# A change to a kernel

A Trainium2 kernel in raw Bass. Each change is traced through the code before it is run; then its result is given, and at the end why.

## The inputs

From the reference program:

~~~python
kernel_name = 'mk_decoder_postln_d2_seqx_r8_329c3f'
~~~

The reference program's inputs, by name, type and shape:

~~~text
x: float32 [32, 128, 128]
ctx_1024: float32 [32, 120, 128]
mask_1x1xSxS2_fk1: float32 [1, 1, 128, 120]
mask_Bx1xSxS2_ff0: float32 [32, 1, 128, 120]
L0_attn_Wq: float32 [128, 128]
L0_attn_Wk: float32 [128, 128]
L0_attn_Wv: float32 [128, 128]
L0_attn_Wc: float32 [128, 128]
L0_attn_terrace_mix: float32 [64]
L0_attn_index_decays: float32 [16, 64]
L0_attn_mega_decays: float32 [16]
L0_xattn_Wq: float32 [128, 128]
L0_xattn_bq: float32 [128]
L0_xattn_Wk: float32 [128, 128]
L0_xattn_bk: float32 [128]
L0_xattn_Wv: float32 [128, 128]
L0_xattn_bv: float32 [128]
L0_xattn_Wo: float32 [128, 128]
L0_xattn_bo: float32 [128]
L0_ffn_router_w: float32 [128, 8]
L0_ffn_w1: float32 [8, 128, 352]
L0_ffn_v1: float32 [8, 128, 352]
L0_ffn_w2: float32 [8, 352, 128]
L0_ffn_bias: float32 [128]
L1_attn_w_qkv: float32 [384, 128]
L1_attn_w_conv1: float32 [128]
L1_xattn_wq: float32 [128, 16, 8]
L1_xattn_wk: float32 [128, 16, 8]
L1_xattn_wv: float32 [128, 16, 8]
L1_xattn_wo: float32 [16, 8, 128]
L1_ffn_weight: float8_e4m3fn [128, 128]
L1_ffn_weight_scale: float32 []
L1_ffn_bias: float32 [128]
~~~

## The kernel

This version passes the check below. Parts that the changes do not touch are left out, as marked.

~~~python
from contextlib import ExitStack
import numpy as np
import concourse.bass as bass
from concourse import mybir
ALU = mybir.AluOpType
ACT = mybir.ActivationFunctionType
AX = mybir.AxisListType
F32 = mybir.dt.float32
F16 = mybir.dt.float16
I32 = mybir.dt.int32
U8 = mybir.dt.uint8
NSEQ, S, D, S2 = 32, 128, 128, 120
H, DH, SEG = 16, 8, 64
NB = 4
NG = NSEQ // NB
NJ, NQ = 4, 4
TERM = 32
NE, FF = 8, 352
CH = [(e, q, min(128, FF - 128 * q)) for e in range(NE) for q in range(3)]
POSITIONS = [("A", 0), ("A", 1), ("A", 2), ("A", 3), ("E", 0), ("E", 1), ("B", 0), ("E", 2), ("B", 1), ("E", 3),
             ("B", 2), ("B", 3)]
# ... lines 22 to 28 stand in the diff
    CHUNKS_AT[_at] = _c
assert len(CHUNKS_AT) == len(CH)
AGENT_PE = {(0, 2): (1,), (0, 3): (2,), (1, 0): (3,), (1, 1): (4,), (1, 3): (5,), (2, 0): (6,), (2, 1): (7,),
            (2, 2): (8,), (3, 0): (9,), (3, 1): (10,), (3, 2): (11,)}
AGENT_DVE = {(0, 3): (2,), (1, 0): (3,), (1, 1): (4,), (1, 2): ("softmax c",), (1, 3): (5,), (2, 0): (6,),
             (2, 1): (7,), (2, 2): (8,), (2, 3): ("softmax n",), (3, 0): (9,), (3, 1): (10,), (3, 2): (11,)}
# ... lines 35 to 41 stand in the diff
        return
    eng.wait_ge(sem, value)
def turn_of(i):
    if not isinstance(i, int):
        return True, True, STEPS * i - 2 * NB, 4
    ab, e = 0 <= i < NG, E_LATE <= i < NG + E_LATE
# ... lines 48 to 55 stand in the diff
    if not here[st]:
# ... lines 57 to 62 stand in the diff
    return [i - late if 0 <= i - late < NG else None for late in (1, 2, 3)]
def program(eng, step):
    for i in range(3):
        for p in range(STEPS):
            step(i, p)
    with eng.Fori(3, NG) as i:
        for p in range(STEPS):
            step(i, p)
    for i in range(NG, LAST + 1):
        for p in range(STEPS if i < LAST else TAIL):
            step(i, p)
def decoder(nc, x_d, ctx_d, mask0_d, mask1_d, w_d, bias_d, terrace_d, decay_d, mega_d, rw_d, w1_d, v1_d,
            w2_d, conv_d, w8_d, wscale_d, ident_d, causal_d, block_d, lower_d, out_d):
    with ExitStack() as ctx:
        def sb(name, shape, dt=F32):
            return ctx.enter_context(nc.sbuf_tensor(name, shape, dt))
        def ps(name):
            return ctx.enter_context(nc.psum_tensor(name, [128, 512], F32))
        def sem(name):
            return ctx.enter_context(nc.semaphore(name))
        pS = [ps("pS0"), ps("pS1")]
        pT = ps("pT")
# ... lines 85 to 87 left out
        ident = sb("ident", [128, 128])
        ident16 = sb("ident16", [128, 128], F16)
        causal = sb("causal", [128, 128])
        block_diag = sb("block_diag", [128, 128])
        lower = sb("lower", [128, NE * NE + NE])
# ... lines 93 to 95 left out
        mask0 = sb("mask0", [128, S2])
        mix = sb("mix", [128, 4])
        decay = sb("decay", [SEG, H])
        mega = sb("mega", [SEG, H])
        rw = sb("rw", [128, NE])
        w1h, w1l = sb("w1h", [128, NE, FF], F16), sb("w1l", [128, NE, FF], F16)
        v1h, v1l = sb("v1h", [128, NE, FF], F16), sb("v1l", [128, NE, FF], F16)
        w2 = sb("w2", [128, NE, 3, 128])
        conv = sb("conv", [128, 1])
        u_col = sb("u_col", [128, 1])
        w8raw = sb("w8raw", [128, 128], U8)
# ... lines 107 to 109 left out
        wscale = sb("wscale", [128, 1])
# ... lines 111 to 125 left out
        qT32 = sb("qT32", [128, DEEP, SEG])
        v32 = sb("v32", [128, DEEP, 128])
        vh = sb("vh", [128, DEEP, H, DH + 1], F16)
        vl = sb("vl", [128, DEEP, H, DH + 1], F16)
# ... lines 130 to 139 stand in the diff
        carry_w = sb("carry_w", [SEG, H])
        carry_h = sb("carry_h", [SEG, H], F16)
        carry_l = sb("carry_l", [SEG, H], F16)
        yo = sb("yo", [128, 2, 128])
        pcs = sb("pcs", [SEG, H])
        vp = sb("vp", [SEG, 128])
# ... lines 146 to 154 left out
        gT32 = sb("gT32", [128, NB, 128])
        gTh, gTl = sb("gTh", [128, NB * 128], F16), sb("gTl", [128, NB * 128], F16)
# ... lines 157 to 165 stand in the diff
        gmv = {s: sb(f"gmv{s}", [128, NB, 2]) for s in "CDF"}
        gve = {s: sb(f"gve{s}", [128, NB]) for s in "CDF"}
# ... lines 168 to 171 left out
        dstat = sb("dstat", [NB, 4])
        fq = sb("fq", [128, 3, NB, 128])
# ... lines 174 to 179 stand in the diff
        s_xT, s_xT_ev = sem("s_xT"), sem("s_xT_ev")
        s_proj, s_proj_ev, s_qT_ev = sem("s_proj"), sem("s_proj_ev"), sem("s_qT_ev")
        s_hi, s_split, s_vhi, s_vsplit = sem("s_hi"), sem("s_split"), sem("s_vhi"), sem("s_vsplit")
        s_splitT, s_splitT_ev = sem("s_splitT"), sem("s_splitT_ev")
        s_score, s_max, s_shift, s_exp = (sem(n) for n in ("s_score", "s_max", "s_shift", "s_exp"))
        s_PT, s_PTh, s_PTl, s_pv = sem("s_PT"), sem("s_PTh"), sem("s_PTl"), sem("s_pv")
        s_pch, s_pcl = sem("s_pch"), sem("s_pcl")
        s_rz, s_rzt, s_yo = sem("s_rz"), sem("s_rzt"), sem("s_yo")
        s_rl, s_rlh, s_rll, s_pcs, s_vp, s_kv, s_kvm, s_lin, s_lin_ev = (sem(n) for n in (
            "s_rl", "s_rlh", "s_rll", "s_pcs", "s_vp", "s_kv", "s_kvm", "s_lin", "s_lin_ev"))
        s_y = sem("s_y")
        s_yT, s_yT_ev, s_proj_out = sem("s_yT"), sem("s_yT_ev"), sem("s_proj_out")
        s_res, s_resb, s_st, s_mv, s_ve, s_rstd = (sem(n) for n in ("s_res", "s_resb", "s_st", "s_mv", "s_ve", "s_rstd"))
        s_ln = {"A": sem("s_lnA"), "B": sem("s_lnB"), "E": sem("s_lnE")}
        s_gT, s_gT_ev, s_gTl = sem("s_gT"), sem("s_gT_ev"), sem("s_gTl")
        s_rt, s_rt_dve, s_rt_exp = sem("s_rt"), sem("s_rt_dve"), sem("s_rt_exp")
        s_gate, s_val, s_gelu, s_h, s_y2, s_yw, s_acc = (sem(n) for n in (
            "s_gate", "s_val", "s_gelu", "s_h", "s_y2", "s_yw", "s_acc"))
        s_gst, s_gmv, s_gve, s_grs, s_gln = ({s: sem(f"s_{n}{s}") for s in "CDF"}
                                             for n in ("gst", "gmv", "gve", "grs", "gln"))
        s_dpe, s_ddve, s_dact = sem("s_dpe"), sem("s_ddve"), sem("s_dact")
        s_fpe, s_fdve, s_fact = sem("s_fpe"), sem("s_fdve"), sem("s_fact")
        block = ctx.enter_context(nc.Block())
        def mw(st):
            return S if st == "A" else S2
# ... lines 205 to 208 left out
        DPE, DDVE, DACT = 11, 18, 4
        FDVE = 13
        @block.sync
        def _(sp):
            def load_x(n):
                reach(sp, s_ln["A"], NB * n)
                sp.dma_start(x0[:], x_d[bass.ds(n * NB, NB)].rearrange("b t d -> t b d")).then_inc(s_x, 16)
            def load_ctxB(n):
                reach(sp, s_ln["B"], NB * n)
                sp.dma_start(ctxB[0:S2], ctx_d[bass.ds(n * NB, NB)].rearrange("b t d -> t b d")).then_inc(s_ctxB, 16)
            def load_E(n):
                reach(sp, s_ln["E"], NB * n)
                sp.dma_start(ctxE[0:S2], ctx_d[bass.ds(n * NB, NB)].rearrange("b t d -> t b d")).then_inc(s_ctxE, 16)
                sp.dma_start(mask1[:], mask1_d[bass.ds(n * NB, NB)].rearrange("b o t m -> t (b o) m")).then_inc(s_mask1, 16)
# ... lines 223 to 269 stand in the diff
                if st == "A":
                    pe.wait_ge(s_x, (n + 1) * 16)
                elif st == "B":
                    pe.wait_ge(s_ln["A"], n * NB + (b + 1))
                    pe.wait_ge(s_ctxB, (n + 1) * 16)
                else:
                    pe.wait_ge(s_gln["D"], n * NB + (b + 1))
                    pe.wait_ge(s_ctxE, (n + 1) * 16)
                reach(pe, s_splitT_ev, k)
                last = pe.transpose(pM[:, 0:128], x_of[st][:, b, :], ident[:])
                if st != "A":
                    last = pe.transpose(pM[:, 128:256], (ctxB if st == "B" else ctxE)[:, b, :], ident[:])
                last.then_inc(s_xT, 1)
# ... lines 283 to 308 left out
            def scores(slot, j):
                st, b, n, k, u = slot
                if j == 0:
                    pe.wait_ge(s_splitT_ev, k + 1)
                reach(pe, s_max, 4 * k + (j - 1))
                r0 = TERM * j
                for g in range(NQ):
                    last = pe.matmul(pS[j % 2][:, 128 * g:128 * g + mw(st)], splitT[r0:r0 + 24, u % 2, 0, g, :],
                                     splitT[r0:r0 + 24, u % 2, 1, g, 0:mw(st)], start=True, stop=True)
                last.then_inc(s_score, 1)
            def probs_T(slot, j):
                st, b, n, k, u = slot
                pe.wait_ge(s_exp, 4 * k + (j + 1))
                reach(pe, s_PTl, 4 * k + j)
                for g in range(NQ):
                    last = pe.transpose(pT[0:mw(st), 128 * g:128 * g + 128], P[:, u % PBUF, j, g, 0:mw(st)], ident[:])
                last.then_inc(s_PT, 1)
            def values(slot):
                st, b, n, k, u = slot
                pe.wait_ge(s_PTl, 4 * k + 4)
                pe.wait_ge(s_vsplit, k + 1)
# ... lines 330 to 336 stand in the diff
                last.then_inc(s_pv, 1)
            def back_pcs(slot):
                st, b, n, k, u = slot
                if st != "A":
                    return
                pe.wait_ge(s_rll, n * NB + (b + 1))
                pe.wait_ge(s_pcl, n * NB + (b + 1))
                pe.wait_ge(s_yo, k + 1)
                for h in range(H):
                    x = NQ * (h % NJ) + h // NJ
                    hi, lo = (t[:, b % 2, x:x + 2, :].rearrange("p x c -> p (x c)") for t in (pch, pcl))
# ... lines 348 to 351 left out
            def back_kv(slot):
# ... lines 353 to 357 left out
                pe.matmul(pO[SEG:128, 128:128 + H], ones[0:SEG, 0:SEG], pcs[:], start=True, stop=True).then_inc(s_kv, 1)
            def back_lin(slot):
# ... lines 360 to 363 left out
                pe.matmul(pO[SEG:128, 0:128], qT32[:, u % DEEP, :], kvm[:], start=True, stop=True).then_inc(s_lin, 1)
            def back_yT(slot):
                st, b, n, k, u = slot
                pe.wait_ge(s_yo, k + 1)
                if st == "A":
                    pe.wait_ge(s_y, n * NB + (b + 1))
                pe.transpose(pO[:, 0:128], yo[:, u % 2, :], ident[:]).then_inc(s_yT, 1)
            def back_out(slot):
                st, b, n, k, u = slot
                pe.wait_ge(s_yT_ev, k + 1)
                pe.matmul(pO[:, 0:128], yT[:], w[:, wbase[st] + WO, :], start=True, stop=True).then_inc(s_proj_out, 1)
            def ffn_xT(n):
                pe.wait_ge(s_ln["B"], NB * (n + 1))
                for b in range(NB):
                    last = pe.transpose(pA[:, 128 * b:128 * b + 128], xb[:, b, :], ident[:])
# ... lines 379 to 384 stand in the diff
            def ffn_out(n, c):
                e, q, m = CH[c]
                pe.wait_ge(s_h, n * len(CH) + (c + 1))
                if q == 0:
                    if e == 0:
                        pe.wait_ge(s_rt_dve, RTD * n + 1)
                    else:
                        pe.wait_ge(s_yw, NE * n + e)
                for b in range(NB):
                    last = pe.matmul(pY[:, 128 * b:128 * b + 128], Hh[0:m, c % 2, 128 * b:128 * b + 128],
# ... lines 395 to 397 left out
            def ffn_chunk(n, c):
                e, q, m = CH[c]
                for bank, hi, lo, done, free in ((pA, w1h, w1l, s_gate, s_gelu), (pB, v1h, v1l, s_val, s_h)):
                    if c == 0:
                        pe.wait_ge(s_gT_ev, 2 * n + 2)
# ... lines 403 to 408 stand in the diff
                    pe.matmul(bank[0:m, :], hi[:, e, fs], gTh[:], start=True, stop=False)
                    pe.matmul(bank[0:m, :], hi[:, e, fs], gTl[:], start=False, stop=False)
                    pe.matmul(bank[0:m, :], lo[:, e, fs], gTh[:], start=False, stop=True).then_inc(done, 1)
                if c >= 1:
                    ffn_out(n, c - 1)
            def agent(n, part):
# ... lines 415 to 420 left out
                if part == 1:
                    pe.wait_ge(s_gln["C"], NB * (n + 1))
                    for b in range(NB):
# ... lines 424 to 431 stand in the diff
                    pe.wait_ge(s_ddve, DDVE * n + needs[part])
                if part == 2:
                    each(col, lambda b: dT[:, b, :], lambda b: u_col[:])
                elif part == 3:
                    each(col, lambda b: xc[:, b, :], lambda b: dcol[:, 0, b:b + 1])
                elif part == 4:
                    pe.matmul(pY[0:NB, 0:128], dcol[:, 1, :], w[:, 13, :], start=True, stop=True).then_inc(s_dpe, 1)
                elif part == 5:
                    pe.matmul(pY[:, 0:NB], drow[:, 1, :], ident[0:NB, 0:NB], start=True, stop=True).then_inc(s_dpe, 1)
# ... lines 441 to 444 left out
                elif part == 8:
                    pe.transpose(pY[0:NB, 0:128], dcol[:, 4, :], ident[:]).then_inc(s_dpe, 1)
                elif part == 9:
                    pe.matmul(pY[:, 0:NB], drow[:, 3, :], ident[0:NB, 0:NB], start=True, stop=True).then_inc(s_dpe, 1)
                elif part == 10:
                    each(col, lambda b: xc[:, b, :], lambda b: dcol[:, 5, b:b + 1])
                elif part == 11:
                    each(lambda b: pB[:, 128 * b:128 * b + 128],
                         lambda b: dcol[:, 6, b:b + 1].to_broadcast([128, 128]), lambda b: w[:, 15, :])
            def fp8_xT(n):
                pe.wait_ge(s_fdve, FDVE * n + 8)
# ... lines 456 to 463 stand in the diff
            def between(i, p, place):
                nC, nD, nF = others_of(i)
                at = (p, place)
                if nD is not None:
                    if at == (0, 0):
                        ffn_out(nD, len(CH) - 1)
                    if at in AGENT_PE:
# ... lines 471 to 480 stand in the diff
                    if at == (5, 0):
                        ffn_router(nC)
# ... lines 483 to 493 stand in the diff
                    scores(g, 1)
                if b: back_pcs(b)
                if v: probs_T(v, 1)
                between(i, p, 1)
                if b: back_kv(b)
                if f: front_proj(f)
                if v: probs_T(v, 2)
# ... lines 501 to 514 stand in the diff
            act.activation(mega[:], mega[:], ACT.Exp, scale=float(SEG)).then_inc(s_setup_act, 1)
            act.activation(ident16[:], ident[:], ACT.Copy).then_inc(s_setup_act, 1)
            def front_xT(slot):
                st, b, n, k, u = slot
                act.wait_ge(s_xT, k + 1)
                reach(act, s_proj, k)
                width = 1 if st == "A" else 2
                act.activation(xcT[:, 0:width, :], pM[:, 0:128 * width].rearrange("p (a c) -> p a c", a=width),
                               ACT.Copy).then_inc(s_xT_ev, 1)
            def front_proj(slot):
# ... lines 525 to 531 left out
                act.activation(v32[:, u % DEEP, :], pM[:, 256:384], ACT.Copy).then_inc(s_proj_ev, 1)
                if st == "A":
                    act.activation(qT32[:, u % DEEP, :], pM[:, 384:448], ACT.Copy).then_inc(s_qT_ev, 1)
# ... lines 535 to 540 left out
            def exp(slot):
                st, b, n, k, u = slot
                for j in range(NJ):
                    act.wait_ge(s_shift, 4 * k + (j + 1))
                    t = P[:, u % PBUF, j, :, 0:mw(st)]
                    act.activation(t, t, ACT.Exp).then_inc(s_exp, 1)
            def probs_hi(slot, j):
# ... lines 548 to 555 stand in the diff
                if st != "A":
                    return
                act.wait_ge(s_exp, 4 * k + 4)
                reach(act, s_pcs, n * NB + (b - 1))
                act.activation(pch[:, b % 2, 0:H, :], P[0:SEG, u % PBUF, :, :, 0:SEG].rearrange("p j g c -> p (j g) c"),
                               ACT.Copy).then_inc(s_pch, 1)
            def back_yT(slot):
                st, b, n, k, u = slot
                act.wait_ge(s_yT, k + 1)
                act.activation(yT[:], pO[:, 0:128], ACT.Copy).then_inc(s_yT_ev, 1)
            def ffn_xT(n):
                act.wait_ge(s_gT, n + 1)
                act.activation(gT32[:].rearrange("p b c -> p (b c)"), pA[:], ACT.Copy).then_inc(s_gT_ev, 1)
                act.activation(gTh[:], pA[:], ACT.Copy).then_inc(s_gT_ev, 1)
# ... lines 570 to 572 left out
            def ffn_chunk(n, c):
# ... lines 574 to 577 left out
                act.activation(G[0:m, c % 2, :], pA[0:m, :], ACT.Gelu).then_inc(s_gelu, 1)
            def agent_xT(n):
                act.wait_ge(s_dpe, DPE * n + 1)
                act.activation(dT[:].rearrange("p b c -> p (b c)"), pA[:], ACT.Copy).then_inc(s_dact, 1)
            def agent_token(n):
                act.wait_ge(s_ddve, DDVE * n + 2)
                act.activation(dcol[:, 7, :], dcol[:, 7, :], ACT.Exp).then_inc(s_dact, 1)
            def agent_exp(n, dve_step, row, stat):
                act.wait_ge(s_ddve, DDVE * n + dve_step)
                act.activation(drow[:, row, :], pY[0:NB, 0:128], ACT.Exp, bias=dstat[:, stat:stat + 1],
                               accum_out=dstat[:, stat + 1:stat + 2]).then_inc(s_dact, 1)
            def fp8_xT(n):
                act.wait_ge(s_fpe, 2 * n + 1)
                act.activation(f16T[:].rearrange("p b c -> p (b c)"), pA[:], ACT.Copy).then_inc(s_fact, 1)
            def between(i, p, place):
                nC, nD, nF = others_of(i)
                at = (p, place)
                if nD is not None:
                    for part in AGENT_PE.get(at, ()):
                        if part == 1: agent_xT(nD)
# ... lines 598 to 604 stand in the diff
                        ffn_xT(nC)
                    if at == (5, 0):
                        ffn_router(nC)
# ... lines 608 to 614 stand in the diff
                between(i, p, 0)
                if v: probs_hi(v, 1)
                between(i, p, 1)
                if f: front_proj(f)
# ... lines 619 to 625 stand in the diff
            m16 = pM[:].bitcast(F16)
            program(act, step)
        @block.gpsimd
        def _(pool):
            for t in (ctxB, ctxE, split, vl, pch, pcl):
                pool.memset(t[:], 0.0)
            pool.memset(vh[:], 1.0)
# ... lines 633 to 643 stand in the diff
                return pool.tensor_scalar(out, in_, 1.0, 1.0, ALU.mult, ALU.mult)
            def front_split(slot):
                st, b, n, k, u = slot
                pool.wait_ge(s_proj_ev, 2 * k + 2)
                reach(pool, s_splitT, k - 1)
# ... lines 649 to 654 left out
                halves(t[:, 1, :, 2, :], qk[:, 1]).then_inc(s_hi, 1)
                halves(vh[:, u % DEEP, :, 0:DH], v).then_inc(s_vhi, 1)
                pool.wait_ge(s_hi, k + 1)
                pool.tensor_tensor(t[:, 0, :, 2, :], qk[:, 0], t[:, 0, :, 0, :], ALU.subtract)
                pool.tensor_tensor(t[:, 1, :, 1, :], qk[:, 1], t[:, 1, :, 0, :], ALU.subtract).then_inc(s_split, 1)
# ... lines 660 to 662 left out
            def shift(slot, j):
# ... lines 664 to 666 left out
                pool.tensor_tensor(t, t, smax[:, u % PBUF, j, :].unsqueeze(2).to_broadcast([128, NQ, mw(st)]),
                                   ALU.subtract).then_inc(s_shift, 1)
            def carry_lo(slot):
# ... lines 670 to 673 left out
                pool.tensor_tensor(pcl[:, b % 2, 0:H, :],
                                   P[0:SEG, u % PBUF, :, :, 0:SEG].rearrange("p j g c -> p (j g) c"),
                                   pch[:, b % 2, 0:H, :], ALU.subtract).then_inc(s_pcl, 1)
            def back_rstd(slot):
                st, b, n, k, u = slot
                pool.wait_ge(s_ve, k + 1)
                pool.tensor_tensor(rstd[:, u % 2:u % 2 + 1], ve[:, u % 2:u % 2 + 1], half[:, 0:1], ALU.pow)\
                    .then_inc(s_rstd, 1)
# ... lines 682 to 687 stand in the diff
                    .then_inc(s_gTl, 1)
                reach(pool, s_gln["D"], NB * n)
                pool.tensor_tensor(acc[:], xb[:], bias[:, 4, :].unsqueeze(1).to_broadcast([128, NB, 128]), ALU.add)\
                    .then_inc(s_acc, 1)
            def ffn_add(n, e):
                pool.wait_ge(s_acc, (NE + 1) * n + (e + 1))
                pool.wait_ge(s_yw, NE * n + (e + 1))
                pool.tensor_tensor(acc[:], acc[:], yw[:, e % 2], ALU.add).then_inc(s_acc, 1)
# ... lines 696 to 708 stand in the diff
                        ffn_start(nC)
                    c = CHUNKS_AT.get(at, 0)
# ... lines 711 to 717 stand in the diff
                    shift(g, 1)
                between(i, p, 1)
                if f: front_split(f)
                between(i, p, 2)
                if g:
# ... lines 723 to 729 stand in the diff
        def _(dve):
            def carry_dve(c):
                dve.memset(idle[:, c:c + 1], 0.0)
            done_setup = [0]
            def step(ins):
                done_setup[0] += 1
# ... lines 736 to 742 stand in the diff
                dve.tensor_scalar(w[:, a, :], w[:, a, :], rs8, None, ALU.mult)
            dve.tensor_scalar(bias[:, 0, :], bias[:, 0, :], rs8, None, ALU.mult)
            step(dve.tensor_scalar(mask0[:], mask0[:], NEG, None, ALU.mult))
            step(dve.tensor_scalar(mix[:, 1:2], mix[:, 1:2], 1.0, None, ALU.add))
            step(dve.reciprocal(mix[:, 2:3], mix[:, 1:2]))
            step(dve.tensor_scalar(mix[:, 3:4], mix[:, 2:3], -1.0, 1.0, ALU.mult, ALU.add))
            step(dve.tensor_scalar(mega[:], mega[:], 0.0, 2.0, ALU.max, ALU.min))
            step(dve.tensor_scalar(mega[:], mega[:], 0.0, None, ALU.mult))
# ... lines 751 to 764 left out
            def front_proj(slot):
# ... lines 766 to 769 left out
                reach(dve, s_proj_out, k - DEEP + 1)
# ... lines 771 to 782 stand in the diff
                mask = {"A": causal[:], "B": mask0[:], "E": mask1[:, b, :]}[st]
                for g in range(NQ):
                    last = dve.tensor_tensor_reduce(P[:, u % PBUF, j, g, 0:m], pS[j % 2][:, 128 * g:128 * g + m], mask,
                                                    1.0, -3e38, ALU.add, ALU.max, smax[:, u % PBUF, j, g:g + 1])
                last.then_inc(s_max, 1)
            def probs_lo(slot, j):
# ... lines 789 to 797 stand in the diff
                st, b, n, k, u = slot
                i = u % 2
                na = n * NB + (b + 1)
                dve.wait_ge(s_pv, k + 1)
                dve.reciprocal(rz[:, i, :], oview()[:, :, DH]).then_inc(s_rz, 1)
                dve.wait_ge(s_rz, k + 1)
                if st == "A":
                    dve.tensor_tensor(carry_w[:], rz[0:SEG, i, :], decay[:], ALU.mult).then_inc(s_rl, 1)
                    dve.wait_ge(s_rl, na)
                    dve.tensor_scalar(rz[:, i, :], rz[:, i, :], mix[:, 2:3], None, ALU.mult).then_inc(s_rzt, 1)
# ... lines 808 to 812 left out
                if st == "A":
                    dve.wait_ge(s_rlh, na)
                    dve.tensor_tensor(carry_l[:], carry_w[:], carry_h[:], ALU.subtract).then_inc(s_rll, 1)
            def back_vp(slot):
# ... lines 817 to 820 left out
                dve.tensor_tensor(vp[:].rearrange("p (h d) -> p h d", h=H),
                                  v32[0:SEG, u % DEEP, :].rearrange("p (h d) -> p h d", h=H),
                                  pO[0:SEG, 0:H].unsqueeze(2).to_broadcast([SEG, H, DH]), ALU.mult).then_inc(s_vp, 1)
                dve.tensor_copy(pcs[:], pO[0:SEG, 0:H]).then_inc(s_vp, 1)
            def back_kvm(slot):
# ... lines 826 to 831 left out
                dve.tensor_tensor(kvm[:], pO[:, 0:128], block_diag[:], ALU.mult).then_inc(s_kvm, 1)
            def back_ylin(slot):
# ... lines 834 to 838 left out
                dve.reciprocal(rsum[SEG:128, :], rsum[SEG:128, :]).then_inc(s_lin_ev, 1)
# ... lines 840 to 851 left out
            def back_res(slot):
                st, b, n, k, u = slot
                i = u % 2
                dve.wait_ge(s_proj_out, k + 1)
                dve.tensor_tensor(res[:, i, :], pO[:, 0:128], x_of[st][:, b, :], ALU.add).then_inc(s_res, 1)
                dve.wait_ge(s_res, k + 1)
                if st == "B":
                    dve.tensor_tensor(res[:, i, :], res[:, i, :], bias[:, 3, :], ALU.add).then_inc(s_resb, 1)
                    dve.wait_ge(s_resb, n * NB + (b + 1))
                dve.bn_stats(st6[:, i, :], res[:, i, :]).then_inc(s_st, 1)
                dve.wait_ge(s_st, k + 1)
                carry_dve(2)
                dve.bn_aggr(mv[:, i, :], st6[:, i, :]).then_inc(s_mv, 1)
                dve.wait_ge(s_mv, k + 1)
                dve.tensor_scalar(ve[:, i:i + 1], mv[:, i, 1:2], EPS, None, ALU.add).then_inc(s_ve, 1)
            def last_norm(slot):
                st, b, n, k, u = slot
                i = u % 2
                dve.wait_ge(s_rstd, k + 1)
                if st == "B":
                    reach(dve, s_acc, (NE + 1) * (n - 1) + 1)
                    reach(dve, s_gT, n)
                dve.tensor_scalar(dst_of[st][:, b, :], res[:, i, :], mv[:, i, 0:1], rstd[:, i:i + 1],
                                  ALU.subtract, ALU.mult).then_inc(s_ln[st], 1)
            def group_stats(s, n, src):
                for b in range(NB):
                    dve.bn_stats(gst[s][:, b, :], src[:, b, :]).then_inc(s_gst[s], 1)
# ... lines 879 to 884 left out
            def group_norm(s, n, src, dst):
                dve.wait_ge(s_grs[s], n + 1)
                for b in range(NB):
                    dve.tensor_scalar(dst[:, b, :], src[:, b, :], gmv[s][:, b, 0:1], grs[s][:, b:b + 1],
                                      ALU.subtract, ALU.mult).then_inc(s_gln[s], 1)
# ... lines 890 to 917 left out
            def ffn_weigh(n, e):
                dve.wait_ge(s_y2, n * len(CH) + 3 * (e + 1))
                if e >= 2:
                    dve.wait_ge(s_acc, (NE + 1) * n + e)
# ... lines 922 to 924 left out
            def ffn_chunk(n, c):
# ... lines 926 to 930 left out
                dve.tensor_tensor(Hh[0:m, c % 2, :], pB[0:m, :], G[0:m, c % 2, :], ALU.mult).then_inc(s_h, 1)
                if q == 0 and e >= 1:
                    ffn_weigh(n, e - 1)
            def agent(n, part):
                def step(number, ins):
                    ins.then_inc(s_ddve, 1)
                    dve.wait_ge(s_ddve, DDVE * n + number)
# ... lines 938 to 968 left out
                elif part == 11:
                    product(11)
                    for b in range(NB):
                        dve.scalar_tensor_tensor(out=acc[:, b, :], in0=pB[:, 128 * b:128 * b + 128],
                                                 scalar=dcol[:, 7, b:b + 1], in1=xc[:, b, :], op0=ALU.mult,
                                                 op1=ALU.add).then_inc(s_ddve, 1)
                    dve.wait_ge(s_ddve, DDVE * (n + 1))
                    group_stats("D", n, acc)
            def fp8_step(n, number, ins):
                ins.then_inc(s_fdve, 1)
                dve.wait_ge(s_fdve, FDVE * n + number)
# ... lines 980 to 993 left out
            def fp8_finish(n):
                dve.wait_ge(s_fpe, 2 * n + 2)
                for b in range(NB):
                    dve.scalar_tensor_tensor(out=facc[:, b, :], in0=pB[:, 128 * b:128 * b + 128],
                                             scalar=fsc[:, 3, b:b + 1], in1=bias[:, 5, :], op0=ALU.mult,
                                             op1=ALU.add).then_inc(s_fdve, 1)
                dve.wait_ge(s_fdve, FDVE * n + 12)
                fp8_step(n, 13, dve.tensor_tensor(facc[:], facc[:], xe[:], ALU.add))
                group_stats("F", n, facc)
            def between(i, p, place):
                nC, nD, nF = others_of(i)
                at = (p, place)
                if nD is not None:
                    if at == (0, 0):
                        ffn_weigh(nD, NE - 1)
                        dve.wait_ge(s_acc, (NE + 1) * (nD + 1))
                        group_stats("C", nD, acc)
                    if at == (0, 1):
                        group_norm("C", nD, acc, xc)
                    for part in AGENT_DVE.get(at, ()):
                        agent(nD, part)
# ... lines 1015 to 1027 stand in the diff
                    if at == (5, 0):
                        router_logits(nC)
                    if at == (5, 1):
                        router_gates(nC)
                    if at in CHUNKS_AT:
# ... lines 1033 to 1047 stand in the diff
                if v: probs_lo(v, 2)
# ... lines 1049 to 1059 stand in the diff
    from concourse.bass_utils import run_bass_kernel_spmd
    a = {k: np.ascontiguousarray(v) for k, v in inputs.items()}
    flat = lambda t: t.reshape(128, 128)
    l1 = a["L1_attn_w_qkv"]
    mats = [a["L0_attn_Wq"].T, a["L0_attn_Wk"].T, a["L0_attn_Wv"].T, a["L0_attn_Wc"].T,
            a["L0_xattn_Wq"], a["L0_xattn_Wk"], a["L0_xattn_Wv"], a["L0_xattn_Wo"],
            flat(a["L1_xattn_wq"]), flat(a["L1_xattn_wk"]), flat(a["L1_xattn_wv"]), flat(a["L1_xattn_wo"]),
            l1[0:128], l1[128:256].T, l1[256:384], l1[256:384].T]
    arrays = {
# ... lines 1069 to 1080 left out
        "lower": np.tile(np.concatenate([np.tril(np.ones((NE, NE)), -1).ravel(), NE - 1.0 - np.arange(NE)]), (128, 1))
# ... lines 1082 to 1093 left out
~~~

## The check

Each version is built for the chip and then run in the instruction-level simulator with its race detector on. The run must end, and the outputs must be finite and agree with the reference within bounds. A version can fail by a data race, a semaphore race, a deadlock, NaN or inf, wrong values, a read of memory that it has not written, or a refusal by the build. The simulator fills memory that was never written with NaN and refuses most reads of bytes that still belong to an earlier tile.

## Change 1, to the kernel above

~~~diff
--- before.py
+++ after.py
@@ -22,7 +22,7 @@
 STEPS = len(POSITIONS)
 E_LATE = 2
 LAST = NG + E_LATE
-TAIL = 5
+TAIL = 6
 CHUNKS_AT = {}
 for _c, _at in enumerate([(5, p) for p in (1, 2, 3)] +
                          [(s, p) for s in range(6, 12) for p in ((0, 1, 2, 3) if s % 2 == 0 else (1, 2, 3))]):
@@ -35,7 +35,7 @@
 NEG = -1000000000.0
 EPS = 1e-5
 DEEP = 6
-PBUF = 4
+PBUF = 3
 WQ, WK, WV, WO = range(4)
 def reach(eng, sem, value):
     if isinstance(value, int) and value <= 0:
@@ -48,8 +48,10 @@
     before = 2 * NB * min(i, NG) + NB * max(0, i - E_LATE)
     return ab, e, before, before % STEPS
 def slot_at(i, p):
+    if i_has_no_step(i, p):
+        return None
     if p < 0:
-        return slot_at(i - 1, p + STEPS) if not isinstance(i, int) or i > 0 else None
+        return slot_at(i - 1, p + STEPS)
     ab, e, before, mod = turn_of(i)
     here = {"A": ab, "B": ab, "E": e}
     st, b = POSITIONS[p]
@@ -57,6 +59,15 @@
         return None
     rank = sum(here[s] for s, _ in POSITIONS[:p])
     return st, b, (i - E_LATE if st == "E" else i), before + rank, (mod + rank) % STEPS
+def slot_before(i, p, count):
+    while count:
+        p -= 1
+        if i_has_no_step(i, p):
+            return None
+        count -= slot_at(i, p) is not None
+    return slot_at(i, p)
+def i_has_no_step(i, p):
+    return isinstance(i, int) and STEPS * i + p < 0
 def others_of(i):
     if not isinstance(i, int):
         return i - 1, i - 2, i - 3
@@ -130,10 +141,9 @@
         split = sb("split", [128, 2, 2, H, 4, DH], F16)
         splitT = sb("splitT", [128, 2, 2, NQ, 128], F16)
         P = sb("P", [128, PBUF, NJ, NQ, 128])
-        wtmp = P[:].rearrange("p i j g c -> p (i j g c)")[:, 0:2 * NE * FF].rearrange("p (a e f) -> p a e f", a=2, e=NE)
         smax = sb("smax", [128, PBUF, NJ, NQ])
-        PTh = sb("PTh", [128, NJ, NQ, 128], F16)
-        PTl = sb("PTl", [128, NJ, NQ, 128], F16)
+        PTh = sb("PTh", [128, 2, NJ, NQ, 128], F16)
+        PTl = sb("PTl", [128, 2, NJ, NQ, 128], F16)
         pch = sb("pch", [SEG, 2, H + 1, SEG], F16)
         pcl = sb("pcl", [SEG, 2, H + 1, SEG], F16)
         rz = sb("rz", [128, 2, H])
@@ -157,9 +167,10 @@
         rt = sb("rt", [128, 8, NB, NE])
         rt64 = sb("rt64", [128, 2, NB, NE, NE])
         rts = sb("rts", [128, 4, NB])
-        G = sb("G", [128, 2, 512])
-        Hh = sb("Hh", [128, 2, 512])
-        yw = sb("yw", [128, 2, NB, 128])
+        ffn_buf = sb("ffn_buf", [128, 3, 2, 512])
+        G, Hh = ffn_buf[:, 0], ffn_buf[:, 1]
+        yw = ffn_buf[:, 2].rearrange("p a (b c) -> p a b c", b=NB)
+        wtmp = ffn_buf[:].rearrange("p a b c -> p (a b c)")[:, 0:NE * FF].rearrange("p (e f) -> p e f", e=NE)
         acc = sb("acc", [128, NB, 128])
         facc = sb("facc", [128, NB, 128])
         gst = {s: sb(f"gst{s}", [128, NB, 6]) for s in "CDF"}
@@ -174,6 +185,7 @@
         fsc = sb("fsc", [128, 4, NB])
         f16T = sb("f16T", [128, NB, 128], F16)
         s_const = sem("s_const")
+        s_wtmp, s_ffn_w, s_ffn_split = sem("s_wtmp"), sem("s_ffn_w"), sem("s_ffn_split")
         s_w = sem("s_w")
         s_setup_dve, s_setup_act, s_setup_pe, s_setup_pool = (sem(f"s_setup_{n}") for n in ("dve", "act", "pe", "pool"))
         s_x, s_ctxB, s_ctxE, s_mask1, s_out = sem("s_x"), sem("s_ctxB"), sem("s_ctxE"), sem("s_mask1"), sem("s_out")
@@ -223,47 +235,52 @@
             def store(n):
                 sp.wait_ge(s_gln["F"], NB * n + NB)
                 sp.dma_start(out_d[bass.ds(n * NB, NB)].rearrange("b t d -> t b d"), yout[:]).then_inc(s_out, 16)
-            reach(sp, s_setup_pool, 1)
-            sp.dma_start(w[:], w_d.rearrange("m p c -> p m c")).then_inc(s_w, 16)
+            sp.dma_start(w[:, 0:4, :], w_d[0:4].rearrange("m p c -> p m c")).then_inc(s_w, 16)
+            load_x(0)
             for dst, src in (
-                (ident[:], ident_d), (causal[:], causal_d), (block_diag[:], block_d), (lower[:], lower_d),
+                (ident[:], ident_d), (causal[:], causal_d), (mix[0:SEG, 0:1], terrace_d), (mix[SEG:128, 0:1], terrace_d),
+                (decay[:], decay_d), (mega[:], mega_d.partition_broadcast(SEG)), (mask0[:], mask0_d[0, 0]),
                 (bias[:].rearrange("p m c -> p (m c)"), bias_d.partition_broadcast(128)),
-                (mask0[:], mask0_d[0, 0]), (mix[0:SEG, 0:1], terrace_d), (mix[SEG:128, 0:1], terrace_d),
-                (decay[:], decay_d), (mega[:], mega_d.partition_broadcast(SEG)), (rw[:], rw_d), (conv[:], conv_d),
-                (w8raw[:], w8_d), (wscale[:], wscale_d.partition_broadcast(128)),
-                (wtmp[:, 0], w1_d.rearrange("e d f -> d e f")), (wtmp[:, 1], v1_d.rearrange("e d f -> d e f")),
+            ):
+                sp.dma_start(dst, src).then_inc(s_const, 16)
+            sp.dma_start(wtmp, w1_d.rearrange("e d f -> d e f")).then_inc(s_wtmp, 16)
+            for dst, src in (
                 (w2[:, :, 0, :], w2_d[:, 0:128, :].rearrange("e p d -> p e d")),
                 (w2[:, :, 1, :], w2_d[:, 128:256, :].rearrange("e p d -> p e d")),
                 (w2[0:96, :, 2, :], w2_d[:, 256:352, :].rearrange("e p d -> p e d")),
             ):
-                sp.dma_start(dst, src).then_inc(s_const, 16)
-            load_x(0)
-            for i in range(3):
+                sp.dma_start(dst, src).then_inc(s_ffn_w, 16)
+            sp.wait_ge(s_setup_pool, 1)
+            load_ctxB(0)
+            load_x(1)
+            sp.wait_ge(s_ffn_split, 4)
+            sp.dma_start(wtmp, v1_d.rearrange("e d f -> d e f")).then_inc(s_wtmp, 16)
+            for i in range(1, 3):
                 if i == E_LATE:
                     load_E(0)
                 load_ctxB(i)
                 load_x(i + 1)
             with sp.Fori(3, NG - 1) as i:
                 load_E(i - E_LATE)
+                load_ctxB(i)
                 store(i - 3)
-                load_ctxB(i)
                 load_x(i + 1)
             load_E(NG - 3)
+            load_ctxB(NG - 1)
             store(NG - 4)
-            load_ctxB(NG - 1)
             for i in range(NG, LAST + 1):
                 if i < LAST:
                     load_E(i - E_LATE)
                 store(i - 3)
             sp.wait_ge(s_out, 16 * NG)
-        n_const = 16 * 19
+        n_const = 16 * 14
         @block.tensor
         def _(pe):
             pe.wait_ge(s_const, n_const)
-            pe.wait_ge(s_w, 16)
+            pe.wait_ge(s_w, 32)
             pe.matmul(pY[:, 0:1], w[:, 12, :], conv[:], start=True, stop=True).then_inc(s_setup_pe, 1)
             pe.wait_ge(s_setup_dve, 13)
-            pe.wait_ge(s_setup_pool, 5)
+            pe.wait_ge(s_setup_pool, 1)
             m16 = pM[:].bitcast(F16)
             def front_xT(slot):
                 st, b, n, k, u = slot
@@ -330,7 +347,7 @@
                 reach(pe, s_res, k)
                 for h in range(H):
                     o = pO[:, (DH + 1) * h:(DH + 1) * (h + 1)]
-                    hi, lo = (t[0:mw(st), h % NJ, h // NJ, :] for t in (PTh, PTl))
+                    hi, lo = (t[0:mw(st), h % NJ, h // NJ, :] for t in (PTh[:, u % 2], PTl[:, u % 2]))
                     pe.matmul(o, hi, vh[0:mw(st), u % DEEP, h, :], start=True, stop=False)
                     pe.matmul(o, hi, vl[0:mw(st), u % DEEP, h, :], start=False, stop=False)
                     last = pe.matmul(o, lo, vh[0:mw(st), u % DEEP, h, :], start=False, stop=True)
@@ -379,6 +396,9 @@
                 last.then_inc(s_gT, 1)
             def ffn_router(n):
                 pe.wait_ge(s_gT_ev, 2 * n + 1)
+                if isinstance(n, int) and n == 0:
+                    pe.wait_ge(s_ffn_w, 16 * 3)
+                    pe.wait_ge(s_ffn_split, 8)
                 for b in range(NB):
                     last = pe.matmul(pY[:, NE * b:NE * b + NE], gT32[:, b, :], rw[:], start=True, stop=True)
                 last.then_inc(s_rt, 1)
@@ -403,6 +423,7 @@
                         pe.wait_ge(s_gTl, n + 1)
                         if bank is pB:
                             reach(pe, s_ddve, DDVE * n)
+                            reach(pe, s_fdve, FDVE * (n - 2) + 12)
                     else:
                         pe.wait_ge(free, n * len(CH) + c)
                     fs = slice(128 * q, 128 * q + m)
@@ -424,8 +445,6 @@
                         last = pe.transpose(pA[:, 128 * b:128 * b + 128], xc[:, b, :], ident[:])
                     last.then_inc(s_dpe, 1)
                     return
-                if part == 11:
-                    reach(pe, s_fdve, FDVE * (n - 1) + 12)
                 if part == 2:
                     pe.wait_ge(s_dact, DACT * n + 1)
                 else:
@@ -456,8 +475,10 @@
                 for b in range(NB):
                     last = pe.transpose(pA[:, 128 * b:128 * b + 128], fq[:, 2, b, :], ident[:])
                 last.then_inc(s_fpe, 1)
-            def fp8_product(n):
+            def fp8_product(n, after_agent):
                 pe.wait_ge(s_fact, n + 1)
+                if after_agent:
+                    pe.wait_ge(s_ddve, DDVE * (n + 2))
                 for b in range(NB):
                     last = pe.matmul(pB[:, 128 * b:128 * b + 128], f16T[:, b, :], w8[:], start=True, stop=True)
                 last.then_inc(s_fpe, 1)
@@ -471,10 +492,10 @@
                         for part in AGENT_PE[at]:
                             agent(nD, part)
                 if nF is not None:
-                    if at == (2, 3):
+                    if at == (4, 0):
                         fp8_xT(nF)
-                    if at == (3, 0):
-                        fp8_product(nF)
+                    if at == (4, 1):
+                        fp8_product(nF, nD is not None)
                 if nC is not None:
                     if at == (4, 3):
                         ffn_xT(nC)
@@ -483,11 +504,13 @@
                     if at in CHUNKS_AT:
                         ffn_chunk(nC, CHUNKS_AT[at])
             def step(i, p):
-                f, g, v, b = (slot_at(i, p - lag) for lag in (0, 1, 3, 4))
+                f, g, v, b, c = (slot_at(i, p - lag) for lag in (0, 1, 3, 4, 5))
+                if c: back_yT(c)
                 if g: scores_split(g)
+                if v: probs_T(v, 0)
+                if c: back_out(c)
+                if f: front_xT(f)
                 if b: values(b)
-                if v: probs_T(v, 0)
-                if f: front_xT(f)
                 between(i, p, 0)
                 if g:
                     scores(g, 0)
@@ -501,14 +524,18 @@
                 if b: back_lin(b)
                 if g: scores(g, 2)
                 between(i, p, 2)
-                if b: back_yT(b)
                 if g: scores(g, 3)
                 if v: probs_T(v, 3)
-                if b: back_out(b)
                 between(i, p, 3)
             program(pe, step)
         @block.scalar
         def _(act):
+            for dst, src in (
+                (w[:, 4:16, :], w_d[4:16].rearrange("m p c -> p m c")), (conv[:], conv_d),
+                (block_diag[:], block_d), (lower[:], lower_d), (rw[:], rw_d),
+                (w8raw[:], w8_d), (wscale[:], wscale_d.partition_broadcast(128)),
+            ):
+                act.dma_start(dst, src).then_inc(s_w if dst.shape == w[:, 4:16, :].shape else s_const, 16)
             act.wait_ge(s_const, n_const)
             act.activation(mix[:, 1:2], mix[:, 0:1], ACT.Exp, scale=-1.0).then_inc(s_setup_act, 1)
             act.activation(decay[:], decay[:], ACT.Exp).then_inc(s_setup_act, 1)
@@ -548,8 +575,8 @@
                 st, b, n, k, u = slot
                 act.wait_ge(s_PT, 4 * k + (j + 1))
                 if j == 0:
-                    reach(act, s_pv, k)
-                act.activation(PTh[0:mw(st), j, :, :], pT[0:mw(st), :].rearrange("p (g l) -> p g l", g=NQ), ACT.Copy)\
+                    reach(act, s_pv, k - 1)
+                act.activation(PTh[0:mw(st), u % 2, j, :, :], pT[0:mw(st), :].rearrange("p (g l) -> p g l", g=NQ), ACT.Copy)\
                     .then_inc(s_PTh, 1)
             def carry_hi(slot):
                 st, b, n, k, u = slot
@@ -598,7 +625,7 @@
                         if part == 2: agent_token(nD)
                         if part == 4: agent_exp(nD, 4, 0, 0)
                         if part == 8: agent_exp(nD, 10, 2, 2)
-                if nF is not None and at == (2, 3):
+                if nF is not None and at == (4, 0):
                     fp8_xT(nF)
                 if nC is not None:
                     if at == (4, 3):
@@ -608,7 +635,8 @@
                     if at in CHUNKS_AT:
                         ffn_chunk(nC, CHUNKS_AT[at])
             def step(i, p):
-                f, g, m, v, b = (slot_at(i, p - lag) for lag in (0, 1, 2, 3, 4))
+                f, g, m, v, c = (slot_at(i, p - lag) for lag in (0, 1, 2, 3, 5))
+                if c: back_yT(c)
                 if g: scores_split(g)
                 if v: probs_hi(v, 0)
                 if f: front_xT(f)
@@ -619,7 +647,6 @@
                 if v: probs_hi(v, 2)
                 if v: carry_hi(v)
                 between(i, p, 2)
-                if b: back_yT(b)
                 if v: probs_hi(v, 3)
                 between(i, p, 3)
                 if m: exp(m)
@@ -633,11 +660,6 @@
             pool.memset(half[:], -0.5)
             pool.memset(ones[:], 1.0).then_inc(s_setup_pool, 1)
             pool.wait_ge(s_const, n_const)
-            pool.tensor_copy(w1h[:], wtmp[:, 0]).then_inc(s_setup_pool, 1)
-            pool.tensor_copy(v1h[:], wtmp[:, 1]).then_inc(s_setup_pool, 1)
-            pool.wait_ge(s_setup_pool, 3)
-            pool.tensor_tensor(w1l[:], wtmp[:, 0], w1h[:], ALU.subtract).then_inc(s_setup_pool, 1)
-            pool.tensor_tensor(v1l[:], wtmp[:, 1], v1h[:], ALU.subtract).then_inc(s_setup_pool, 1)
             def carry_pool(c):
                 pool.tensor_tensor(idle_pool[:, c:c + 1], half[:, 0:1], half[:, 0:1], ALU.add)
             def halves(out, in_):
@@ -682,6 +704,13 @@
             def group_rstd(s, n):
                 pool.wait_ge(s_gve[s], n + 1)
                 pool.tensor_tensor(grs[s][:], gve[s][:], half[:], ALU.pow).then_inc(s_grs[s], 1)
+            def split_weights(hi, lo, a):
+                t = ffn_buf[:].rearrange("p a b c -> p (a b c)")[:, 0:NE * FF]
+                pool.wait_ge(s_wtmp, 16 * (a + 1))
+                flat = lambda w: w[:].rearrange("p e f -> p (e f)")
+                halves(flat(hi), t).then_inc(s_ffn_split, 2)
+                pool.wait_ge(s_ffn_split, 4 * a + 2)
+                pool.tensor_tensor(flat(lo), t, flat(hi), ALU.subtract).then_inc(s_ffn_split, 2)
             def ffn_start(n):
                 pool.wait_ge(s_gT_ev, 2 * n + 2)
                 pool.tensor_tensor(gTl[:], gT32[:].rearrange("p b c -> p (b c)"), gTh[:], ALU.subtract)\
@@ -696,13 +725,16 @@
             def between(i, p, place):
                 nC, nD, nF = others_of(i)
                 at = (p, place)
+                if isinstance(i, int) and i == 0 and place == 0:
+                    if p == 4: split_weights(w1h, w1l, 0)
+                    if p == 9: split_weights(v1h, v1l, 1)
                 if nD is not None:
                     if at == (0, 0):
                         ffn_add(nD, NE - 1)
                         group_rstd("C", nD)
                     if at == (3, 3):
                         group_rstd("D", nD)
-                if nF is not None and at == (3, 2):
+                if nF is not None and at == (4, 3):
                     group_rstd("F", nF)
                 if nC is not None:
                     if at == (4, 3):
@@ -711,7 +743,8 @@
                     if c > 0 and c % 3 == 0:
                         ffn_add(nC, c // 3 - 1)
             def step(i, p):
-                f, g, v, b = (slot_at(i, p - lag) for lag in (0, 1, 3, 4))
+                f, g, v, c = (slot_at(i, p - lag) for lag in (0, 1, 3, 5))
+                if c: back_rstd(c)
                 between(i, p, 0)
                 if g:
                     shift(g, 0)
@@ -723,7 +756,6 @@
                     shift(g, 2)
                     shift(g, 3)
                 if v: carry_lo(v)
-                if b: back_rstd(b)
                 between(i, p, 3)
             program(pool, step)
         @block.vector
@@ -736,7 +768,7 @@
                 ins.then_inc(s_setup_dve, 1)
                 dve.wait_ge(s_setup_dve, done_setup[0])
             dve.wait_ge(s_const, n_const)
-            dve.wait_ge(s_w, 16)
+            dve.wait_ge(s_w, 32)
             dve.wait_ge(s_setup_act, 4)
             rs8 = 1.0 / float(np.sqrt(DH))
             for a in (0, 4, 8):
@@ -771,12 +803,14 @@
                 dve.tensor_tensor(qk32[:, u % DEEP].rearrange("p a c -> p (a c)"), pM[:, 0:256],
                                   bias[:, 0:2, :].rearrange("p a c -> p (a c)"), ALU.add).then_inc(s_proj_ev, 1)
                 dve.tensor_tensor(v32[:, u % DEEP, :], pM[:, 256:384], bias[:, 2, :], ALU.add).then_inc(s_proj_ev, 1)
-            def scores(slot, j):
+            def scores(slot, j, old=None):
                 st, b, n, k, u = slot
                 m = mw(st)
                 dve.wait_ge(s_score, 4 * k + (j + 1))
                 if j == 0:
-                    reach(dve, s_proj_out, k - PBUF + 1)
+                    reach(dve, s_PTl, 4 * (k - PBUF + 1))
+                    if old and old[0] == "A":
+                        dve.wait_ge(s_pcl, old[2] * NB + (old[1] + 1))
                 if st == "E" and j == 0:
                     dve.wait_ge(s_mask1, (n + 1) * 16)
                 carry_dve(j % 2)
@@ -789,9 +823,9 @@
                 st, b, n, k, u = slot
                 dve.wait_ge(s_PTh, 4 * k + (j + 1))
                 if j == 0:
-                    reach(dve, s_pv, k)
-                dve.tensor_tensor(PTl[0:mw(st), j, :, :], pT[0:mw(st), :].rearrange("p (g l) -> p g l", g=NQ),
-                                  PTh[0:mw(st), j, :, :], ALU.subtract).then_inc(s_PTl, 1)
+                    reach(dve, s_pv, k - 1)
+                dve.tensor_tensor(PTl[0:mw(st), u % 2, j, :, :], pT[0:mw(st), :].rearrange("p (g l) -> p g l", g=NQ),
+                                  PTh[0:mw(st), u % 2, j, :, :], ALU.subtract).then_inc(s_PTl, 1)
             def oview():
                 return pO[:, 0:H * (DH + 1)].rearrange("p (h d) -> p h d", h=H)
             def back_y(slot):
@@ -1015,13 +1049,13 @@
                     if at == (3, 3):
                         group_norm("D", nD, acc, xd)
                 if nF is not None:
-                    if at == (2, 1):
+                    if at == (3, 0):
                         fp8_scale(nF)
-                    if at == (2, 2):
+                    if at == (3, 1):
                         fp8_round(nF)
-                    if at == (3, 1):
+                    if at == (4, 2):
                         fp8_finish(nF)
-                    if at == (4, 0):
+                    if at == (5, 0):
                         reach(dve, s_out, 16 * nF)
                         group_norm("F", nF, facc, yout)
                 if nC is not None:
@@ -1033,15 +1067,15 @@
                         ffn_chunk(nC, CHUNKS_AT[at])
             def step(i, p):
                 f, g, v, b, c = (slot_at(i, p - lag) for lag in (0, 1, 3, 4, 5))
+                if v: probs_lo(v, 0)
+                if c: back_res(c)
                 if b: back_y(b)
-                if v: probs_lo(v, 0)
                 between(i, p, 0)
                 if g:
-                    scores(g, 0)
+                    scores(g, 0, slot_before(i, p - 1, PBUF))
                     scores(g, 1)
                 if b: back_vp(b)
                 if v: probs_lo(v, 1)
-                if c: last_norm(c)
                 between(i, p, 1)
                 if b: back_kvm(b)
                 if f: front_proj(f)
@@ -1049,11 +1083,11 @@
                 if b: back_ylin(b)
                 if g: scores(g, 2)
                 between(i, p, 2)
+                if c: last_norm(c)
                 if g: scores(g, 3)
                 if v: probs_lo(v, 3)
-                if b: back_res(b)
                 between(i, p, 3)
-            dve.wait_ge(s_setup_pool, 5)
+            dve.wait_ge(s_setup_pool, 1)
             program(dve, step)
 def kernel(**inputs):
     import concourse.bacc as bacc
~~~

### Trace

1. The hunks, in order.
   - TAIL 5→6 and PBUF 4→3. `slot_at` gets a guard, and `slot_before` is new.
   - `PTh`/`PTl` are doubled. `wtmp` moves from P to a new `ffn_buf`, which also holds G, Hh and yw.
   - New semaphores `s_wtmp`, `s_ffn_w` and `s_ffn_split`.
   - Sync loads are reordered, some go to the scalar queue, n_const is 16·14, `s_w` is 32, and the `s_setup_pool` waits become 1.
   - PE: values use `u % 2`. The router waits for the FFN weights, chunk 0 waits on `s_fdve`, agent part 11 loses that wait, and `fp8_product` gains `s_ddve`.
   - fp8 places move to (3,0)…(5,0). `back_yT`, `back_out`, `back_res` and `back_rstd` go to lag 5, and `last_norm` goes after place 2.
   - Pool: `split_weights` runs inside step 0. DVE: `scores` waits on `s_PTl` and `s_pcl`.

2. Setup counts. The sync list is ident, causal, mix twice, decay, mega, mask0 and bias, so 8. The scalar list adds conv, block_diag, lower, rw, w8raw and wscale, so 6. The total 14·16 = 224 equals n_const. `s_w` gets 16 from w[0:4] and 16 from w[4:16], and waiters ask for 32. Both waits ask for the full sum, so order between the queues does not matter. `dst.shape` equals [128,12,128] only for the w piece. The pool memsets ctxB and ctxE. `sp.wait_ge(s_setup_pool, 1)` stands before `load_ctxB(0)` and before every `load_E`. The earlier DMAs target nothing in the printed memset list.

3. FFN weights. `ffn_buf` has 3·2·512 = 3072 floats per partition and wtmp takes 8·352 = 2816. The w1 DMA brings `s_wtmp` to 16. Pool at i=0, p=4 waits for 16, writes w1h (split=2), waits 2, writes w1l (split=4). Sync waits 4 and only then loads v1 (`s_wtmp` 32). Pool at p=9 waits 32, and split goes to 6, then 8. Can G be written over wtmp early? Gelu waits for `s_gate`, which follows `ffn_router(0)` on PE with `wait_ge(s_ffn_split, 8)`. DVE's Hh and yw writes come behind the same chain. w2 is covered by `s_ffn_w` 48. The compute increment is 2, whereas the Trainium skill's overview gives 1 for compute semaphores. The values agree among themselves, and no printed line refuses it.

4. Deadlock at p=9? Sync reaches the v1 load after `load_x(1)`, which needs `s_lnA` 4. A3 is position 3, so its `last_norm` runs at p=8 after place 2. That needs `back_rstd` at pool's p=8 start, which precedes pool's p=9 wait. PE's B fronts at p=6 and p=8 need lnA 1 and 2, given at p=5 and p=6, and B3 at p=11 needs 4, given at p=8. `s_ctxB` 16 comes from a load issued before `load_x(1)`. No cycle.

5. Steady sync order. In iteration i: `load_E(i-2)` needs E3 of the previous iteration (9+5=14, p=2). `load_ctxB(i)` needs B3 (11+5=16, p=4). `store(i-3)` needs F at (5,0). `load_x(i+1)` needs A3 at p=8. Times ascend 2, 4, 5, 8, and users come at p=4 (E0), p=6 (B0) and p=0 of the next. `s_out` 16·nF at DVE asks for the store of the previous iteration. Tail: i=8, 9, 10 store 5, 6, 7. TAIL=6 includes (5,0), needed for the last `group_norm("F")`.

6. P with three buffers. Slot k writes P[k%3], last used by k-3. The wait is `s_PTl` ≥ 4(k-2), all four of k-3. That chain covers PE's transposes (s_PT, s_PTh), exp and shift, so smax too. Does anyone else read P? `carry_hi` on ACT and `carry_lo` on pool do, for A slots. `old` is k-3, and the wait is `s_pcl` ≥ n·NB+b+1. For k=3: PTl 4, old A0, pcl 1. `carry_lo` subtracts pch, so it must follow `s_pch`; its wait line is left out. Pool issued `carry_lo(k-3)` one step earlier, so no hang. 12%3=0, so u stays consistent between the loop (mod 4) and the integer turns next to it, 2 and 8 (12i-8, mod 4).

7. `slot_before` at edges. For i=0 it returns None before the first step. In the Fori, p=0 gives g at position 11 of i-1, and old is three back, position 8. At the first trip i-1=2 has every station, so the symbolic result holds. At i=8, gaps are skipped and integer turns answer. `slot_at` goes back through i-1 whenever p<0, and the guard stops it below step zero.

8. PTh/PTl doubled. Slot k writes half k%2 after `s_pv` ≥ k-1, meaning values of k-2 are done. PE reads the same `u % 2`. In a dense run values(k-2) ran one step before probs(k).

9. pO moved to lag 5. PE per step: `back_yT(c)` (waits `s_yo`, for A `s_y`), `back_out(c)` (waits `s_yT_ev`), then `values(b)` with `reach(s_res, k)`. DVE: `probs_lo(v,0)`, `back_res(c)`, `back_y(b)`. DVE's first item needs `probs_T(v,0)` and `probs_hi(v,0)`, both before anything that waits on DVE in this step. `values(b)` waits for `back_res(c)`, which waits for `back_out(c)`, earlier on PE. Pool's `back_rstd(c)` needs only `s_ve`, which that same chain provides. ACT opens with `back_yT(c)`, whose transpose opens PE's step. Closed without a cycle.

10. fp8 on pA. PE (4,0) writes pA after `s_fdve` 13n+8. The agent copy of pA was awaited at part 2 (`s_dact`). `fp8_product` waits `s_fact` before `ffn_xT` at (4,3) reuses pA.

11. fp8 on pB. Part 11 at (3,2) precedes the product at (4,1). With nD=nF+1, the wait DDVE·(nF+2) is exactly agent nD's end. At i=10 nD is None, but `s_fdve` 13·7+8 comes from DVE after agent 7's waited end. Chunk 0 at (5,1) waits 13(n-2)+12 with nF=n-2, given at (4,2); n=0 and n=1 give -14 and -1, skipped. Is part 11's removed wait missed? Chunk 0 of the previous iteration has already waited for that product's reader, and `ffn_out` of chunk 23 waits for the last `s_h`. At i=9, where no chunks run, the product of i=9 is followed only by i=10's.

12. Norm order. E3's `last_norm` at p=2 place 2 precedes `fp8_scale` at (3,0). `xe` is rewritten from p=9, after the add at (4,2). lnB for `ffn_xT` at (4,3) comes at DVE p=4 after place 2, before place 3. A0's new norm at p=5 follows B3's residual read at p=4. Pool's F rstd at (4,3) lies between DVE's (4,2) and (5,0), ahead of `ffn_start`.

13. Space. P loses 8 KiB, PTh and PTl gain 4 KiB each, smax shrinks, and `ffn_buf` replaces equal bytes. Three more semaphores stay within the 256 on the core, of which some are reserved.

14. Weighing. No printed line leaves a fault. The riskiest new access is DVE's write of P[k%3] over carry data still being read, closed by the `s_pcl` wait on `old`. Doubt remains only over left-out waits and the increment by 2. The forecast is a pass.

Verdict before the run: it passes the check (chance of passing: 80 in 100).

### Result

The version passed the check.

## Why change 1 passed

A near version deadlocked:

~~~text
DeadlockException: Deadlock detected!
simulate(): machine quiescent with 41 timeline(s) still parked — deadlock:
  core 0 I-10758: parked on SemWait { wait: SyncWait { sync_type: semaphore, id: 126, ant_name: Some("s_max"), wait_mode: sem_ge_imm, wait_value: Some(13), wait_reg: None }, receive_overhead_ns: 35 }
  core 0 I-12321: parked on SemWait { wait: SyncWait { sync_type: semaphore, id: 150, ant_name: Some("s_proj_out"), wait_mode: sem_ge_imm, wait_value: Some(1), wait_reg: None }, receive_overhead_ns: 7 }
[cut]
~~~

From that version to this one:

~~~diff
--- before.py
+++ after.py
@@ -49,6 +49,8 @@
     return ab, e, before, before % STEPS
 def slot_at(i, p):
+    if i_has_no_step(i, p):
+        return None
     if p < 0:
-        return slot_at(i - 1, p + STEPS) if not isinstance(i, int) or i > 0 else None
+        return slot_at(i - 1, p + STEPS)
     ab, e, before, mod = turn_of(i)
     here = {"A": ab, "B": ab, "E": e}
@@ -58,4 +60,13 @@
     rank = sum(here[s] for s, _ in POSITIONS[:p])
     return st, b, (i - E_LATE if st == "E" else i), before + rank, (mod + rank) % STEPS
+def slot_before(i, p, count):
+    while count:
+        p -= 1
+        if i_has_no_step(i, p):
+            return None
+        count -= slot_at(i, p) is not None
+    return slot_at(i, p)
+def i_has_no_step(i, p):
+    return isinstance(i, int) and STEPS * i + p < 0
 def others_of(i):
     if not isinstance(i, int):
@@ -793,10 +804,12 @@
                                   bias[:, 0:2, :].rearrange("p a c -> p (a c)"), ALU.add).then_inc(s_proj_ev, 1)
                 dve.tensor_tensor(v32[:, u % DEEP, :], pM[:, 256:384], bias[:, 2, :], ALU.add).then_inc(s_proj_ev, 1)
-            def scores(slot, j):
+            def scores(slot, j, old=None):
                 st, b, n, k, u = slot
                 m = mw(st)
                 dve.wait_ge(s_score, 4 * k + (j + 1))
                 if j == 0:
-                    reach(dve, s_proj_out, k - PBUF + 1)
+                    reach(dve, s_PTl, 4 * (k - PBUF + 1))
+                    if old and old[0] == "A":
+                        dve.wait_ge(s_pcl, old[2] * NB + (old[1] + 1))
                 if st == "E" and j == 0:
                     dve.wait_ge(s_mask1, (n + 1) * 16)
@@ -1060,5 +1073,5 @@
                 between(i, p, 0)
                 if g:
-                    scores(g, 0)
+                    scores(g, 0, slot_before(i, p - 1, PBUF))
                     scores(g, 1)
                 if b: back_vp(b)
~~~

The easiest place to break was reuse of P with `PBUF = 3`. Slot 3 (A3) enters at p=3, and its scores run at p=4 (lag 1). They overwrite P[0], which slot 0 used. Slot 0's `probs_lo` and `carry_lo` ran at p=3 (lag 3), but its `back_out` runs only at p=5 (lag 5).

In the near version DVE waited with `reach(dve, s_proj_out, k - PBUF + 1)`, which is 1 for k=3. PE posts that first increment at p=5. At p=4, PE's `back_kv(b)`, ahead of `scores(g, 2)`, waits for `s_vp` ≥ 2, and DVE gives that, like `s_max` count 4·3+1 = 13, only after its own wait. The message shows both values: `s_max` parked at 13 and `s_proj_out` parked at 1. It does not name the engines. By the code DVE's `scores(g, 0)` stands at the `s_proj_out` wait; the wait in pool's `shift` is left out, and the `s_max` line is pool's, since PE stops at `back_kv` before `scores(g, 2)`. PE's line of this cycle is in the cut part of the message.

The passing version asks for what frees the buffer: `reach(dve, s_PTl, 4 * (k - PBUF + 1))`, which is 4 at k=3, met at p=3. For an A slot, pool also reads P. `slot_before(i, p - 1, PBUF)` gives slot 0, and the wait is `s_pcl` ≥ 1, also met at p=3. The deciding rule comes from the code: an in-order wait must not need an increment that the other engine issues behind a wait of its own that in turn needs something issued behind the first wait. What happens without the `s_pcl` wait is not run.

The trace in hindsight. The forecast was right. Step 6 decided it: for k=3 it counted `s_PTl` 4 and `s_pcl` 1 and found slot 0's carry one step earlier. Step 7 confirmed that the old slot is the third before the scored one, and step 9 traced the lag-5 chain that the near version's wait collided with. Step 6 left open the wait inside `carry_lo`, whose line is left out, and step 12 relies on which tensors `x_of` and `dst_of` name, also left out. The clean run settles both for the simulator, along with step 3's doubt about the increment of 2. What a chip does with that increment is not run.

To carry over. When a ring loses a buffer and a later stage moves further back, compute for the first reuse the step at which the awaited count is issued and the step of the wait. Then check that the wait covers every reader of the buffer, here both `s_PTl` and `s_pcl`.
